# A change to a kernel

A Trainium2 kernel in raw Bass. Each change is traced through the code before it is run; then its result is given, and at the end why.

## The inputs

From the reference program:

~~~python
kernel_name = 'mk_decoder_postln_d1_seqx_r4_542f23'
~~~

The reference program's inputs, by name, type and shape:

~~~text
x: float32 [8, 512, 256]
ctx_1024: float32 [8, 512, 256]
L0_attn_Wqkv: float32 [256, 768]
L0_attn_Wout: float32 [256, 256]
L0_xattn_w_q: float32 [256, 256]
L0_xattn_b_q: float32 [256]
L0_xattn_w_k: float32 [256, 256]
L0_xattn_b_k: float32 [256]
L0_xattn_w_v: float32 [256, 256]
L0_xattn_b_v: float32 [256]
L0_xattn_w_o: float32 [256, 256]
L0_xattn_b_o: float32 [256]
L0_ffn_gate_w: float32 [8, 256]
L0_ffn_we_gate: float32 [8, 256, 256]
L0_ffn_we_up: float32 [8, 256, 256]
L0_ffn_we_down: float32 [8, 256, 256]
L0_ffn_ws_gate: float32 [512, 256]
L0_ffn_ws_up: float32 [512, 256]
L0_ffn_ws_down: float32 [256, 512]
~~~

## The kernel

This version passes the check below. Parts that the changes do not touch are left out, as marked.

~~~python
import concourse.bass as bass
from concourse import mybir
from contextlib import ExitStack
import numpy as np
F32 = mybir.dt.float32
F32R = mybir.dt.float32r
ALU = mybir.AluOpType
ACT = mybir.ActivationFunctionType
AX = mybir.AxisListType
P = 128
B, T, D = 8, 512, 256
H, HD = 16, 16
TT = T // P
FC = D // P
HG = 4
NG = H // HG
HM = H // FC
# ... lines 18 to 23 stand in the diff
EPS = 1e-5
SIDE = 64
NPROD = 3 * HD
HI, LO = 0, 1
SLOTS = 4
WCOL = {n: i * D for i, n in enumerate(("q", "k", "v", "w0", "cq", "ck", "cv", "w1"))}
NW = len(WCOL) * D
FIRST, SECOND = 0, 1
# ... lines 32 to 48 stand in the diff
       "ot0": TT, "ot1": TT, "nm0": NG, "nm1": NG, "x": 1, "c": 1}
ORDER = [task for half in (FIRST, SECOND) for s in sorted(TASKS[half]) for task in TASKS[half][s]
         if task[0] in PER and task[0] not in ("x", "c")]
assert len(ORDER) % 2 == 0
SPLIT = ("q", "k", "ck", "cq", "xt", "nt0", "nt1", "nm0", "nm1", "x", "c")
def exists(b):
    return not isinstance(b, int) or 0 <= b < B
def upto(kind, b, n):
    return b * PER[kind] + n + 1
def wait_alone(eng, s, value, met, least):
# ... lines 59 to 65 stand in the diff
        def sem(name):
            return ctx.enter_context(nc.semaphore(name))
        w = sb("w", [P, 2, FC, NW], F32R)
        ident = sb("ident", [P, P])
        trig = sb("trig", [P, 2, T])
        bcol = sb("bcol", [P, 3, FC])
        bo = sb("bo", [P, D])
        xin = sb("xin", [P, TT, D])
        raw = sb("raw", [P, FC, T])
        xf = sb("xf", [P, 2, FC, T], F32R)
        cf = sb("cf", [P, 2, FC, T], F32R)
        nf = cf
        ot = sb("ot", [P, NG, T])
        on = sb("on", [P, TT, D])
        res = sb("res", [P, TT, D])
        rot = res[:, :, :].rearrange("p (a u) d -> p a (u d)", a=2)
        cosq = sb("cosq", [P, 2, T])
        stage = sb("stage", [P, FC, SLOTS, T], F32R)
        qk = sb("qk", [P, 2, H // 2, T], F32R)
        va = sb("va", [P, 2, TT, H, 2 * HD])
        prob = sb("prob", [P, 2, HG, T])
        nm = sb("nm", [P, 2, HG * TT])
        mst = sb("mst", [HG * TT, 2, 2, P], F32R)
        rden = sb("rden", [P, TT, H])
        x1 = sb("x1", [P, TT, D])
        x1b = sb("x1b", [P, TT, D])
# ... lines 92 to 98 left out
        ps_sc = ctx.enter_context(nc.psum_tensor("ps_sc", [P, NSC, T], F32))
        ps_max = ctx.enter_context(nc.psum_tensor("ps_max", [P, NMX, T], F32))
        ps_out = ctx.enter_context(nc.psum_tensor("ps_out", [P, T], F32))
        ps_job = ctx.enter_context(nc.psum_tensor("ps_job", [P, 2, T], F32))
        x2_rows = x2[0:B * T, :].rearrange("(i t p) d -> i p t d", t=TT, p=P)
        raw_w = [sem("raw_w0"), sem("raw_w1")]
        w_hi, w_ready, consts = sem("w_hi"), sem("w_ready"), sem("consts")
        consts_dma = sem("consts_dma")
        in_sem = {n: sem(f"{n}_in") for n in ("x", "c", "xin")}
        job_done = {k: sem(f"{k}_done") for k in PER if k not in ("x", "c")}
        read = {k: sem(f"{k}_read") for k in job_done}
        hi_done = {k: sem(f"{k}_hi") for k in SPLIT}
        lo_done = {k: sem(f"{k}_lo") if k in ("q", "k", "x", "c") else read[k] for k in SPLIT}
# ... lines 112 to 118 stand in the diff
        mrow_in = [[sem(f"mrow_in{a}{g}") for g in range(2)] for a in range(2)]
        rden_done, stat_done, mv_done, var_done, rstd_done, ln_done = (
            [sem(f"{n}{a}") for a in range(2)] for n in ("rden", "stat", "mv", "var", "rstd", "ln"))
        x1b_done, x2_out, cleared = sem("x1b_done"), sem("x2_out"), sem("cleared")
# ... lines 123 to 128 stand in the diff
                return a if exists(a[1]) else None
            cur = one(half, k)
            nxt = one(SECOND, k) if half == FIRST else one(FIRST, k + 1)
            h, p, prv = half, k, None
            while prv is None and not (isinstance(p, int) and p < -1):
                h, p = (SECOND, p - 1) if h == FIRST else (FIRST, p)
                prv = one(h, p)
            return cur, nxt, prv
        def unfinished(h, k):
            return exists(k if h == SECOND else k - 2)
        def every_period(eng, half):
            for k in (-1, 0, 1):
                half(FIRST, k)
                half(SECOND, k)
            with eng.Fori(2, B - 1) as k:
                half(FIRST, k)
                half(SECOND, k)
            for k in (B - 1, B, B + 1):
                half(FIRST, k)
                half(SECOND, k)
        def bank(kind, n):
            return ps_job[:, [t[:2] for t in ORDER].index((kind, n)) % 2, :]
        def maxima_of(s, cur, nxt):
            inst, first = (cur, TT * (s + LEAD)) if s + LEAD < STEPS else (nxt, TT * (s + LEAD - STEPS))
            return [(inst, n) for n in range(first, first + TT)] if inst else []
        def wait_done(eng, s, kind, b, n):
            if exists(b):
                eng.wait_ge(s, upto(kind, b, n))
        def place_of(n):
            g, u, i = n // (HG * TT), n // TT % HG, n % TT
# ... lines 159 to 161 left out
        def staged_w(a):
            return prob[:, :, :, :].rearrange("p a h t -> p (a h t)").rearrange("p (f n) -> p f n", f=FC)[:, :, columns(a)]
        @block.sync
        def _(sp):
            for a in (SELF, CROSS):
                sp.dma_start(staged_w(a), w_att[:, :, columns(a)]).then_inc(raw_w[a], 16)
            sp.dma_start(trig[:, :, :], tables).then_inc(consts_dma, 16)
            sp.dma_start(bcol[:, :, :], b_cols).then_inc(consts_dma, 16)
            sp.dma_start(bo[:, :], bo_rows).then_inc(consts_dma, 16)
            def mrows(a, b, g):
                sp.wait_ge(read[f"nm{a}"], upto(f"nm{a}", b, g))
                for part in (HI, LO):
                    for par in range(2):
                        row, of = SIDE * par + NPROD + part, slice(2 * TT * par, 2 * TT * par + 2 * TT)
                        sp.dma_start(
                            qk[row:row + 1, 0, 2 * g:2 * g + 2, :].rearrange("o h (c q) -> o (h c) q", q=P).bitcast(F32),
                            mst[of, g % 2, part, :].bitcast(F32)).then_inc(mrow_in[a][g % 2], 16)
            def stack(inst, before, g):
                a, b = inst
                m, rows = g // 2, slice(64 * (g % 2), 64 * (g % 2) + 64)
# ... lines 182 to 202 stand in the diff
                                         src.rearrange("(h y d) t -> y d h t", y=2, d=HD)[par]).then_inc(stack_in[a][g], 16)
            spare_rows = [rows[B * T:, :].rearrange("(k p a) d -> k p a d", k=B, p=SPARE_P) for rows in (sums, x2)]
            shares = slots_x.rearrange("g p t d -> (g p t) d").rearrange("(k p a) d -> k p a d", k=B, p=P)
            def load(name, dst, src, b, ready):
                if ready is not None:
                    wait_alone(sp, *ready, consts_dma, 48)
                sp.dma_start(dst, src[b, :, :, :]).then_inc(in_sem[name], 16)
            def half(h, k):
                cur, nxt, prv = instances(h, k)
                last = cur or prv
                if h == SECOND and isinstance(k, int) and k == -1:
                    sp.wait_ge(consts, 6)
                    sp.wait_ge(w_hi, 1)
                    sp.wait_ge(w_ready, 1)
                if cur:
                    stack(cur, prv, NG - 1)
                if h == FIRST:
                    if exists(k + 1):
                        load("x", raw[:, :, :], xT, k + 1, (lo_done["c"], upto("c", k - 1, 0)) if exists(k - 1) else None)
                    if exists(k):
                        load("xin", xin[:, :, :], x, k, (read["w0"], upto("w0", k - 1, 1)) if exists(k - 1) else None)
# ... lines 224 to 239 stand in the diff
                        sp.dma_start(shares[k, :, :, :], zeros[:, :].unsqueeze(1).to_broadcast([P, CLEAR, ROW])) \
                            .then_inc(cleared, 16)
# ... lines 242 to 248 stand in the diff
                        stack(nxt, last, s // TT - 1)
            every_period(sp, half)
            sp.wait_ge(x2_out, B * 16)
            sp.wait_ge(cleared, 3 * B * 16)
        @block.gpsimd
        def _(pool):
            nc.gpsimd.memset(ident[:, :], 0.0).then_inc(consts, 1)
            pool.wait_ge(consts, 1)
            nc.gpsimd.affine_select(out=ident[:, :], in_=ident[:, :], compare_op=ALU.not_equal, fill=1.0,
                                    base=0, pattern=[[-1, P]], channel_multiplier=1).then_inc(consts, 1)
# ... lines 259 to 264 left out
            def split_lo(kind, b, n, out, value, high):
                pool.wait_ge(hi_done[kind], upto(kind, b, n))
                nc.gpsimd.tensor_tensor(out, value, high.bitcast(F32), ALU.subtract).then_inc(lo_done[kind], 1)
            def half(h, k):
                for s in range(STEPS):
                    for kind, n, b in tasks(h, s, k):
                        if kind in ("q", "k"):
                            c = 0 if kind == "q" else 1
                            pool.wait_ge(read[kind], upto(kind, b, n))
                            nc.gpsimd.tensor_tensor(rot[:, c, :], rot[:, c, :], trig[:, 1, :], ALU.mult) \
                                .then_inc(sin_done[kind], 1)
                            pool.wait_ge(sin_done[kind], upto(kind, b, n))
                            nc.gpsimd.tensor_tensor(cosq[:, c, :], cosq[:, c, :], rot[:, c, :], ALU.add) \
                                .then_inc(roped[kind], 1)
                        if kind in ("qf", "kf"):
                            c = 0 if kind == "qf" else 1
                            split_lo(kind[0], b, n, stage[:, n, 2 * c + LO, :], cosq[:, c, :], stage[:, n, 2 * c, :])
                        if kind == "x":
                            split_lo("x", b, 0, xf[:, LO, :, :], raw[:, :, :], xf[:, HI, :, :])
                        if kind == "c":
                            split_lo("c", b, 0, cf[:, LO, :, :], raw[:, :, :], cf[:, HI, :, :])
                        if kind in ("w0", "w1"):
# ... lines 287 to 290 left out
                            pool.wait_ge(var_done[a], upto(kind, b, n))
                            nc.gpsimd.tensor_tensor(rstd[:, at, :], rstd[:, at, :], mhalf[:, at, :], ALU.pow) \
                                .then_inc(rstd_done[a], 1)
                        if kind == "x1b":
                            pool.wait_ge(ln_done[SELF], b * TT + TT)
                            wait_done(pool, read["w1"], "w1", b - 1, 1)
                            for t in range(TT):
                                nc.gpsimd.tensor_tensor(x1b[:, t, :], x1[:, t, :], bo[:, :], ALU.add) \
                                    .then_inc(x1b_done, 1)
            every_period(pool, half)
        @block.scalar
        def _(act):
            act.wait_ge(consts, 5)
            nc.scalar.activation(qk[96:P, 1, :, :].rearrange("p h t -> p (h t)"), one[96:P, :].to_broadcast([P - 96, H // 2 * T]),
                                 ACT.Copy).then_inc(w_hi, 1)
            for a in (SELF, CROSS):
                act.wait_ge(raw_w[a], 16)
                nc.scalar.activation(w[:, HI, :, columns(a)], staged_w(a), ACT.Copy).then_inc(w_hi, 1)
            act.wait_ge(consts_dma, 48)
            def split_hi(kind, b, n, out, value, bias=None):
                if kind in job_done and kind not in ("q", "k"):
                    act.wait_ge(job_done[kind], upto(kind, b, n))
                if bias is None:
                    ins = nc.scalar.activation(out, value, ACT.Copy)
                else:
                    ins = nc.scalar.activation(out, value, ACT.Identity, bias=bias)
                ins.then_inc(hi_done[kind], 1)
            def mrow_wait(inst, g):
                a, b = inst
                act.wait_ge(mrow_in[a][g % 2], b * 128 + (g // 2) * 64 + 64)
            def head_outputs(inst, before, g):
                a, b = inst
                act.wait_ge(pv_done[a], b * STEPS + TT * g + TT)
# ... lines 324 to 336 stand in the diff
                    a = SELF if kind == "v" else CROSS
                    if exists(b - 1):
                        act.wait_ge(pv_done[a], (b - 1) * STEPS + STEPS)
                    act.wait_ge(job_done[kind], upto(kind, b, n))
                    nc.scalar.activation(va[:, a, 2 * n:2 * n + 2, :, 0:HD],
                                         bank(kind, n).rearrange("p (t h d) -> p t h d", t=2, h=H),
                                         ACT.Copy).then_inc(read[kind], 1)
                if kind == "x":
                    act.wait_ge(in_sem["x"], b * 16 + 16)
                    wait_done(act, job_done["cq"], "cq", b - 2, 1)
                    split_hi("x", b, 0, xf[:, HI, :, :], raw[:, :, :])
                if kind == "c":
                    act.wait_ge(in_sem["c"], b * 16 + 16)
                    wait_done(act, job_done["w0"], "w0", b, 1)
                    split_hi("c", b, 0, cf[:, HI, :, :], raw[:, :, :])
                if kind == "ck":
                    act.wait_ge(self_out[n], (b + 1 if exists(b + 1) else b) * 16 + 16)
                    split_hi(kind, b, n, stage[:, n, 2, :], bank(kind, n), bcol[:, 1, n:n + 1])
                if kind == "cq":
                    act.wait_ge(self_out[n], (b + 1 if exists(b + 1) else b) * 16 + 16)
                    split_hi(kind, b, n, stage[:, n, 0, :], bank(kind, n), bcol[:, 0, n:n + 1])
                if kind == "nt1":
                    wait_done(act, job_done["cv"], "cv", b + 1, 1)
                    split_hi(kind, b, n, nf[:, HI, n, :], bank(kind, n), bcol[:, 2, n:n + 1])
                if kind == "nt0":
                    wait_done(act, job_done["w1"], "w1", b - 2, 1)
                    split_hi(kind, b, n, nf[:, HI, n, :], bank(kind, n))
# ... lines 364 to 387 stand in the diff
                            if j == 0:
                                if s >= 2:
                                    act.wait_ge(pv_done[a], b * STEPS + s - 1)
                                elif prv:
                                    act.wait_ge(pv_done[prv[0]], prv[1] * STEPS + STEPS - 1 + s)
                            nc.scalar.activation(prob[:, s % 2, j, :], ps_sc[:, (HG * s + j) % NSC, :],
                                                 ACT.Exp, scale=HD ** -0.5).then_inc(exp_done[a], 1)
                    if s == 0 and unfinished(h, k):
                        head_outputs(prv, older, NG - 1)
                    if cur and s % TT == 0 and s:
                        head_outputs(cur, prv, s // TT - 1)
            every_period(act, half)
        @block.vector
        def _(dve):
            nc.vector.memset(qk[32:SIDE, 1, :, :].bitcast(F32), 1.0).then_inc(w_ready, 1)
            for a in (SELF, CROSS):
                dve.wait_ge(w_hi, 2 + a)
                nc.vector.tensor_tensor(w[:, LO, :, columns(a)], staged_w(a), w[:, HI, :, columns(a)].bitcast(F32),
# ... lines 406 to 408 left out
            def split_lo(kind, b, n, out, high, bias=None, value=None):
                value = bank(kind, n) if value is None else value
                dve.wait_ge(hi_done[kind], upto(kind, b, n))
# ... lines 412 to 417 left out
            def maximum(inst, before, n):
                (a, b), g = inst, n // (HG * TT)
# ... lines 420 to 422 left out
                if n % (HG * TT) == 0:
                    if g >= 2:
                        dve.wait_ge(job_done[f"nm{a}"], upto(f"nm{a}", b, g - 2))
                    elif before:
                        dve.wait_ge(job_done[f"nm{before[0]}"], upto(f"nm{before[0]}", before[1], g + 2))
                nc.vector.tensor_reduce(nm[:, g % 2, r:r + 1], ps_max[:, n % NMX, :], axis=AX.X, op=ALU.max,
                                        negate=True).then_inc(max_done[a], 1)
            def task(kind, n, b):
                if kind in ("q", "k"):
                    c = 0 if kind == "q" else 1
                    if n:
                        dve.wait_ge(lo_done[kind], upto(kind, b, n - 1))
                    elif exists(b - 1):
                        dve.wait_ge(lo_done[kind], upto(kind, b - 1, 1))
                    if n == 0 and exists(b - 3):
                        dve.wait_ge(x2_out, (b - 3) * 16 + 16)
                    if n == 0 and exists(b - 2):
                        dve.wait_ge(ln_done[SELF], (b - 2) * TT + TT)
                    dve.wait_ge(job_done[kind], upto(kind, b, n))
# ... lines 442 to 454 left out
                if kind in ("nm0", "nm1"):
                    split_lo(kind, b, n, mst[:, n % 2, LO, :], mst[:, n % 2, HI, :],
                             value=bank(kind, n)[0:HG * TT, 0:P])
                if kind in ("ot0", "ot1"):
                    a = int(kind[2])
                    heads = bank(kind, n).rearrange("p (h e) -> p h e", h=H)
                    if n == 0:
                        wait_done(dve, job_done["nt1"] if a == SELF else job_done["nt0"],
                                  "nt1" if a == SELF else "nt0", b - 2 if a == SELF else
                                  (b + 1 if exists(b + 1) else b), 1)
                    dve.wait_ge(job_done[kind], upto(kind, b, n))
                    nc.vector.reciprocal(rden[:, n, :], heads[:, :, HD]).then_inc(rden_done[a], 1)
                    dve.wait_ge(rden_done[a], upto(kind, b, n))
# ... lines 468 to 470 left out
                if kind in ("w0", "w1"):
                    a, at = int(kind[1]), slice(2 * n, 2 * n + 2)
                    if a == SELF:
                        dve.wait_ge(in_sem["xin"], b * 16 + 16)
                        wait_done(dve, roped["k"], "k", b + 1, 1)
                        if not exists(b + 1) and n == 0 and exists(b - 2):
                            dve.wait_ge(x2_out, (b - 2) * 16 + 16)
                    else:
                        dve.wait_ge(x1b_done, b * TT + 2 * n + 2)
                        if n == 0:
                            dve.wait_ge(ln_done[SELF], (b + 1 if exists(b + 1) else b) * TT + TT)
                        if n == 0 and not exists(b + 1) and exists(b - 1):
                            dve.wait_ge(x2_out, (b - 1) * 16 + 16)
                    dve.wait_ge(job_done[kind], upto(kind, b, n))
                    nc.vector.tensor_tensor(res[:, at, :], bank(kind, n).rearrange("p (t n) -> p t n", t=2),
                                            (x1b if a else xin)[:, at, :], ALU.add).then_inc(read[kind], 1)
                    dve.wait_ge(read[kind], upto(kind, b, n))
# ... lines 488 to 492 left out
                if kind in ("ln0", "ln1"):
                    a = int(kind[2])
                    if a == SELF:
                        wait_done(dve, job_done["xt"], "xt", b - 1, 1)
                        if exists(b - 1):
                            dve.wait_ge(x1b_done, (b - 1) * TT + TT)
                    for t in range(TT):
                        dve.wait_ge(rstd_done[a], b * 2 + t // 2 + 1)
                        nc.vector.tensor_scalar((res if a else x1)[:, t, :], res[:, t, :], mv[:, t, 0:1],
                                                rstd[:, t, :], ALU.subtract, ALU.mult).then_inc(ln_done[a], 1)
            def half(h, k):
# ... lines 504 to 512 stand in the diff
            every_period(dve, half)
        @block.tensor
        def _(pe):
            pe.wait_ge(w_ready, 2)
            pe.wait_ge(consts, 6)
            pe.wait_ge(w_hi, 1)
            def products(out, pairs):
                parts = [(a, b) for a, b in ((HI, HI), (HI, LO), (LO, HI))]
                for n, (l, r) in enumerate(pairs):
                    for k, (a, b) in enumerate(parts):
# ... lines 523 to 525 left out
            def free_bank(kind, n, k):
                at = [t[:2] for t in ORDER].index((kind, n)) - 2
                while True:
                    prev, m, off = ORDER[at % len(ORDER)]
                    b = k + off if at >= 0 else k - 1 + off
                    if exists(b):
# ... lines 532 to 535 left out
                pe.wait_ge(read[prev], upto(prev, b, m))
            def by_feature(kind, n, src):
                c = WCOL[kind] + P * n
                return products(bank(kind, n), [(lambda a, f=f: w[:, a, f, c:c + P], lambda b, f=f: src[:, b, f, :])
                                                for f in range(FC)])
            def by_token(kind, n, src):
                c = WCOL[kind]
                for part in range(2):
                    t = P * (2 * n + part)
                    ins = products(bank(kind, n)[:, D * part:D * part + D],
                                   [(lambda a, f=f: src[:, a, f, t:t + P], lambda b, f=f: w[:, b, f, c:c + D])
                                    for f in range(FC)])
                return ins
            def turn(kind, n, src):
                for t in range(TT):
                    ins = nc.tensor.transpose(bank(kind, n)[:, P * t:P * t + P], src[:, t, P * n:P * n + P], ident[:, :])
                return ins
            def job(kind, n, b, k):
                free_bank(kind, n, k)
                if kind in ("q", "k", "v"):
                    pe.wait_ge(lo_done["x"], upto("x", b, 0))
                    ins = (by_token if kind == "v" else by_feature)(kind, n, xf)
                elif kind in ("ck", "cv"):
                    pe.wait_ge(lo_done["c"], upto("c", b, 0))
                    ins = (by_token if kind == "cv" else by_feature)(kind, n, cf)
                elif kind == "cq":
                    pe.wait_ge(lo_done["xt"], upto("xt", b, 1))
                    ins = by_feature(kind, n, xf)
                elif kind in ("ot0", "ot1"):
                    pe.wait_ge(oev_done[int(kind[2])], b * NG + NG)
                    for g in range(NG):
                        ins = nc.tensor.transpose(bank(kind, n)[:, P * g:P * g + P], ot[:, g, P * n:P * n + P], ident[:, :])
                elif kind in ("nt0", "nt1"):
                    a = kind[2]
                    pe.wait_ge(read[f"ot{a}"], upto(f"ot{a}", b, TT - 1))
                    ins = turn(kind, n, on)
                elif kind in ("w0", "w1"):
                    a = kind[1]
                    pe.wait_ge(lo_done[f"nt{a}"], upto(f"nt{a}", b, 1))
                    ins = by_token(kind, n, nf)
                elif kind == "xt":
                    pe.wait_ge(ln_done[SELF], b * TT + TT)
                    ins = turn(kind, n, x1)
                else:
                    a = int(kind[2])
                    pe.wait_ge(max_done[a], b * NMAX + (n + 1) * HG * TT)
                    ins = nc.tensor.transpose(bank(kind, n)[0:HG * TT, 0:P], nm[:, n % 2, :], ident[:, :])
                ins.then_inc(job_done[kind], 1)
            def scores_max(inst, before, n):
                (a, b), g = inst, n // (HG * TT)
                par, pair, c = place_of(n)
                rows = slice(SIDE * par, SIDE * par + NPROD)
# ... lines 588 to 591 left out
                elif before:
                    pe.wait_ge(max_done[before[0]], before[1] * NMAX + NMAX)
                nc.tensor.matmul(ps_max[:, n % NMX, :], qk[rows, 0, pair, P * c:P * c + P], qk[rows, 1, pair, :],
                                 start=True, stop=True).then_inc(smax_done[a], 1)
            def scores(inst, before, s, j):
                (a, b), g, c = inst, s // TT, s % TT
                h, n = HG * g + j, HG * s + j
                if n >= NSC:
                    pe.wait_ge(exp_done[a], b * NMAX + n - NSC + 1)
                elif before:
# ... lines 602 to 604 left out
                rows = slice(SIDE * (h % 2), SIDE * (h % 2) + NPROD + 2)
                nc.tensor.matmul(ps_sc[:, n % NSC, :], qk[rows, 1, h // 2, P * c:P * c + P], qk[rows, 0, h // 2, :],
                                 start=True, stop=True).then_inc(st_done[a], 1)
            def head_outputs(inst, before, s):
                (a, b), g, c = inst, s // TT, s % TT
                pe.wait_ge(exp_done[a], b * NMAX + HG * s + HG)
                if s == 0:
                    v = "cv" if a else "v"
                    pe.wait_ge(read[v], upto(v, b, 1))
                if c == 0:
                    if g:
                        pe.wait_ge(oev_done[a], b * NG + g)
                    elif before:
                        pe.wait_ge(oev_done[before[0]], before[1] * NG + NG)
                for j in range(HG):
                    ins = nc.tensor.matmul(ps_out[32 * j:32 * j + 32, :], va[:, a, c, HG * g + j, :],
# ... lines 621 to 623 left out
            def half(h, k):
                cur, nxt, prv = instances(h, k)
                if h == FIRST and isinstance(k, int) and k == 0:
                    pe.wait_ge(w_ready, 5)
                for s in range(STEPS):
                    ahead = [(inst, prv if inst is cur else cur or prv, n) for inst, n in maxima_of(s, cur, nxt)]
                    for j in range(HG):
                        if j == PV_AT:
                            if s == 0 and unfinished(h, k):
                                head_outputs(prv, None, STEPS - 1)
                            if s and cur:
                                head_outputs(cur, prv, s - 1)
                        if cur:
# ... lines 637 to 646 stand in the diff
EXPERTS = list(range(NE, NE + NSHARED)) + list(range(NE))
NX = len(EXPERTS)
I = 256
IC = I // P
CAP = -(-5 * B * T * 2 // (4 * NE))
PLACES = NE * CAP
CH = 256
CT = CH // P
NCH = CAP // CH
CHUNKS = NE * NCH
CLEAR = PLACES // (B * P)
assert CAP % CH == 0 and NE % 2 == 0 and NCH >= 4
# ... lines 659 to 663 left out
TOKENS = B * T
ROW_W, ROW_N = D, D + NE
ROW = D + 2 * NE
# ... lines 667 to 676 left out
SPARE_A = CAP // (B * SPARE_P)
def moe_phase(nc, x2, slots_x, sums, w_moe, w_gate, index, numbers, out):
    with ExitStack() as ctx:
        def sb(name, shape, dt=F32):
            return ctx.enter_context(nc.sbuf_tensor(name, shape, dt))
        def sem(name):
            return ctx.enter_context(nc.semaphore(name))
        w1 = sb("we1", [P, 2, 3, FC, I], F32R)
        wraw = sb("weraw", [P, 2, 3, FC, I])
        wg = sb("wg", [P, 2, FC, NE], F32R)
        wgraw = sb("wgraw", [P, FC, NE])
        ident = sb("ident2", [P, P])
        before = sb("before", [P, P], BF16)
# ... lines 690 to 720 left out
        with nc.sbuf_tensor("we", [P, 3, 2, 3, FC, I], F32R) as shared_room:
            w0, w2, w3 = (shared_room[:, k, :, :, :, :] for k in range(3))
# ... lines 723 to 731 left out
        w_in = [sem("w_in0"), sem("w_in1")]
        wg_in, idx_in = sem("wg_in"), sem("idx_in")
        w_hi, w_lo, consts, ready = sem("we_hi"), sem("we_lo"), sem("consts2"), sem("ready")
        x_in = [sem(f"x2_in{q}") for q in range(HELD)]
        xt_done, xhi_done, xlo_done = sem("xt2_done"), sem("xhi_done"), sem("xlo_done")
        logits_done, shift_done, exp_done, step_done, cnt_done = (
            sem("logits_done"), sem("shift_done"), sem("rexp_done"), sem("step_done"), sem("cnt_done"))
        gu_done, silu_done, h_done, hhi_done, hlo_done = (
            sem("gu_done"), sem("silu_done"), sem("h_done"), sem("hhi_done"), sem("hlo_done"))
        dn_done, ym_done = sem("dn_done"), sem("ym_done")
        sums_out = [sem("sums_out0"), sem("sums_out1")]
        scattered = [sem(f"scattered{q}") for q in range(HELD)]
        xs_in = [sem(f"xs_in{c}") for c in range(NCH)]
        picked = sem("picked")
        added = [sem(f"added{c}") for c in range(NCH)]
        even_in = [sem(f"even_in{s}") for s in range(3)]
        odd_in = [sem(f"odd_in{n}") for n in range(HELD)]
        both_done, total_done, moments_done, rstd_done, norm_done = (
            sem("both_done"), sem("total_done"), sem("moments_done"), sem("rstd2d"), sem("norm_done"))
        out_done = sem("out_done")
# ... lines 752 to 792 left out
        def _(sp):
            def load_block(i):
                sp.dma_start(xin[:, i % HELD, :, 0:D], odd_rows[i]).then_inc(x_in[i % HELD], 16)
# ... lines 796 to 817 left out
            def load_chunk(g, c):
                sp.dma_start(xs[:, c, :, :], slots_x[g]).then_inc(xs_in[c], 16)
# ... lines 820 to 837 left out
            def load_odd(n):
                sp.dma_start(xin[:, n % HELD, :, 0:D], odd_rows[JOBS[B + n][0]]).then_inc(odd_in[n % HELD], 16)
# ... lines 840 to 862 left out
        def _(pool):
# ... lines 864 to 868 left out
            nc.gpsimd.memset(xin[:, :, :, D:ROW], 0.0).then_inc(consts, 1)
# ... lines 870 to 900 left out
            def both(n):
                pool.wait_ge(even_in[n // 3], 16 * (2 if n // 3 == 2 else 3))
                pool.wait_ge(odd_in[n % HELD], 16 * (n // HELD + 1))
                nc.gpsimd.tensor_tensor(total(n), total(n), xin[:, n % HELD, :, 0:D], ALU.add).then_inc(both_done, 1)
# ... lines 905 to 922 left out
        def _(act):
            act.wait_ge(wg_in, 16)
            nc.scalar.activation(wg[:, HI, :, :], wgraw[:, :, :], ACT.Copy).then_inc(w_hi, 1)
            def split_hi(at, par, loaded):
                act.wait_ge(w_in[par], 16 * loaded)
                nc.scalar.activation(weights[at][:, HI, :, :, :].rearrange("p a f i -> p (a f i)"),
                                     wraw[:, par, :, :, :].rearrange("p a f i -> p (a f i)"),
                                     ACT.Copy).then_inc(w_hi, 1)
            def x_hi(i, f):
                act.wait_ge(xt_done, i * FC + f + 1)
                nc.scalar.activation(xf[:, i, HI, f, :], ps_t[:, 0, :], ACT.Copy).then_inc(xhi_done, 1)
# ... lines 934 to 945 left out
            def h_hi(j, c):
# ... lines 947 to 952 left out
                nc.scalar.activation(hf[:, j % 2, HI, c, :], h[:, c, :], ACT.Copy).then_inc(hhi_done, 1)
# ... lines 954 to 1046 left out
        def _(dve):
# ... lines 1048 to 1058 left out
            def x_lo(i, f):
                dve.wait_ge(xhi_done, i * FC + f + 1)
# ... lines 1061 to 1175 left out
            def chunk_lo(g, p):
                dve.wait_ge(xhi_done, TURNS + g + 1)
                x_part = xf[:, B - 2 + p, :, :, 0:CH]
                nc.vector.tensor_tensor(x_part[:, LO, :, :], ps_t[:, p, :].rearrange("p (f t) -> p f t", f=FC),
                                        x_part[:, HI, :, :].bitcast(F32), ALU.subtract).then_inc(xlo_done, 1)
            def chunk(kk, j):
# ... lines 1182 to 1190 left out
                nc.vector.tensor_tensor(hf[:, p, LO, :, 0:CH], h[:, p, :].rearrange("p (c t) -> p c t", c=IC),
                                        hf[:, p, HI, :, 0:CH].bitcast(F32), ALU.subtract).then_inc(hlo_done, 1)
# ... lines 1193 to 1228 left out
        def _(pe):
# ... lines 1230 to 1252 left out
            def gate_up(j, c):
                i, n = JOBS[j]
                for kind in range(2):
# ... lines 1256 to 1260 left out
                    products(ps_gu[:, 2 * c + kind, :],
                             [(lambda a, f=f: weights[n][:, a, kind, f, P * c:P * c + P], lambda b, f=f: xf[:, i, b, f, :])
                              for f in range(FC)]).then_inc(gu_done, 1)
# ... lines 1264 to 1280 left out
            def score(i):
                pe.wait_ge(xlo_done, i * FC + FC)
# ... lines 1283 to 1305 left out
            def chunk_turn(g, p, c, e):
# ... lines 1307 to 1312 left out
                for f in range(FC):
# ... lines 1314 to 1317 left out
            def chunk_down(g, p, at):
# ... lines 1319 to 1323 left out
                for t in range(CT):
                    ins = products(ps_dn[:, p, D * t:D * t + D],
# ... lines 1326 to 1328 left out
            def chunk(kk, j):
# ... lines 1330 to 1335 left out
                for kind in range(2):
                    pe.wait_ge(h_done if kind else silu_done, of_chunk(g - 2))
                    for c in range(IC):
                        ins = products(ps_gu[:, 2 * p + kind, CH * c:CH * c + CH],
                                       [(lambda a, f=f: weights[at][:, a, kind, f, P * c:P * c + P],
                                         lambda b, f=f: xf[:, B - 2 + p, b, f, 0:CH]) for f in range(FC)])
# ... lines 1342 to 1347 left out
                    gate_up(j, c)
                down(j - 1)
            chunk_turn(0, 0, 0, 0)
            down(LATE - 1)
            by_pairs(pe, CHUNKS, chunk, NCH)
            gate_up(LATE, 0)
            chunk_down(CHUNKS - 1, (CHUNKS - 1) % 2, 3)
            gate_up(LATE, 1)
            for j in range(LATE + 1, NJ):
                for c in range(IC):
# ... lines 1358 to 1368 stand in the diff
def layout(inp):
    f = {k: np.asarray(v) for k, v in inp.items()}
    def by_token(a):
        return np.ascontiguousarray(a.reshape(a.shape[0], TT, P, D).transpose(0, 2, 1, 3))
    def by_feature(a):
        return np.ascontiguousarray(a.transpose(0, 2, 1).reshape(a.shape[0], FC, P, T).transpose(0, 2, 1, 3))
    def col(b):
        return b.reshape(FC, P).transpose(1, 0)
    w_all = np.concatenate([f["L0_attn_Wqkv"], f["L0_attn_Wout"]]
                           + [f[f"L0_xattn_w_{n}"].T for n in ("q", "k", "v", "o")], axis=1)
    inv_freq = (1.0 / np.float32(10000.0) ** (np.arange(0, HD, 2, dtype=np.float32) / np.float32(HD))).astype(np.float32)
    angle = np.arange(T, dtype=np.float32)[None, :] * inv_freq[np.arange(P) % (HD // 2)][:, None]
    sign = np.where(np.arange(P) % 2 == 0, -1.0, 1.0).astype(np.float32)[:, None]
    def shared(a):
        return a.reshape(NSHARED, I, D)
    gate = np.concatenate([f["L0_ffn_we_gate"], shared(f["L0_ffn_ws_gate"])]).transpose(0, 2, 1)
    up = np.concatenate([f["L0_ffn_we_up"], shared(f["L0_ffn_ws_up"])]).transpose(0, 2, 1)
    down = np.concatenate([f["L0_ffn_we_down"].transpose(0, 2, 1), shared(f["L0_ffn_ws_down"].T)])
    w_moe = np.ascontiguousarray(np.stack([gate, up, down], axis=1).reshape(NX, 3, FC, P, I).transpose(0, 3, 1, 2, 4))
    return {
        "x": by_token(f["x"]), "xT": by_feature(f["x"]), "cT": by_feature(f["ctx_1024"]),
        "w_att": np.ascontiguousarray(w_all.reshape(FC, P, NW).transpose(1, 0, 2)),
        "tables": np.stack([np.cos(angle), np.sin(angle) * sign], axis=1).astype(np.float32),
        "b_cols": np.ascontiguousarray(np.stack([col(f[f"L0_xattn_b_{n}"]) for n in ("q", "k", "v")], axis=1)),
        "w_moe": w_moe, "w_gate": np.ascontiguousarray(f["L0_ffn_gate_w"].T.reshape(FC, P, NE).transpose(1, 0, 2)),
        "index": np.ascontiguousarray(np.broadcast_to(
            np.stack([np.arange(NE, dtype=np.float32) - NE, np.arange(NE, dtype=np.float32) * CAP])[:, None, :],
            (P, 2, TT, NE))),
        "numbers": np.concatenate([np.arange(TT) * P - TOKENS, np.arange(CAP // P) * P])
        .astype(np.float32)[None, :, None] + np.arange(P, dtype=np.float32)[:, None, None],
        "bo_rows": np.ascontiguousarray(np.broadcast_to(f["L0_xattn_b_o"], (P, D))),
    }
def kernel(**inputs):
# ... lines 1402 to 1406 left out
    out = nc.dram_tensor("out", [B, P, TT, D], F32, kind="ExternalOutput").ap()
    scratch = {n: nc.dram_tensor(n, s, F32, kind="Internal").ap() for n, s in SCRATCH.items()}
    program(nc, ap, scratch, out)
    r = run(nc, [arrays], core_ids=[0])
    got = np.asarray(r.results[0]["out"])
    return np.ascontiguousarray(got.transpose(0, 2, 1, 3).reshape(B, T, D))
~~~

## The check

Each version is built for the chip and then run in the instruction-level simulator with its race detector on. The run must end, and the outputs must be finite and agree with the reference within bounds. A version can fail by a data race, a semaphore race, a deadlock, NaN or inf, wrong values, a read of memory that it has not written, or a refusal by the build. The simulator fills memory that was never written with NaN and refuses most reads of bytes that still belong to an earlier tile.

## Change 1, to the kernel above

~~~diff
--- before.py
+++ after.py
@@ -18,6 +18,7 @@
 NSC, NMX = 2, 3
 LEAD = 7
 PV_AT = 2
+NM_AT = 1
 JOB_AT = 3
 STEPS = NG * TT
 NMAX = H * TT
@@ -32,17 +33,16 @@
 SELF, CROSS = 0, 1
 TASKS = {
     FIRST: {
-        0: [("cq", 0, -1), ("ck", 0, -1)], 1: [("nm0", 1, 0), ("ot1", 0, -2), ("cq", 1, -1)], 2: [("ot1", 1, -2)],
-        3: [("ot1", 2, -2), ("ck", 1, -1)], 4: [("ot1", 3, -2), ("cv", 0, -1)], 5: [("nm0", 2, 0), ("cv", 1, -1)],
-        7: [("nt1", 0, -2)], 8: [("nt1", 1, -2)], 9: [("nm0", 3, 0), ("w1", 0, -2)],
-        10: [("w1", 1, -2)], 11: [("x", 0, 1)], 12: [("ln1", 0, -2)], 13: [("nm1", 0, -1), ("x1b", 0, -1)],
+        0: [("ck", 0, -1)], 1: [("nm0", 1, 0), ("ot1", 0, -2)], 2: [("ot1", 1, -2), ("cq", 1, -1)],
+        3: [("ot1", 2, -2), ("ck", 1, -1)], 4: [("ot1", 3, -2), ("cv", 0, -1)], 5: [("nm0", 2, 0), ("cv", 1, -1)], 7: [("nt1", 0, -2)],
+        8: [("nt1", 1, -2)], 9: [("nm0", 3, 0), ("w1", 0, -2)], 10: [("w1", 1, -2)], 11: [("x", 0, 1)],
+        12: [("ln1", 0, -2)], 13: [("nm1", 0, -1), ("x1b", 0, -1)], 15: [("q", 0, 1)],
     },
     SECOND: {
-        0: [("q", 0, 1)], 1: [("nm1", 1, -1), ("ot0", 0, 0), ("k", 0, 1), ("qf", 0, 1)], 2: [("ot0", 1, 0)],
-        3: [("kf", 0, 1), ("ot0", 2, 0), ("q", 1, 1)], 4: [("k", 1, 1), ("qf", 1, 1), ("ot0", 3, 0)],
-        5: [("nm1", 2, -1), ("kf", 1, 1), ("v", 0, 1)], 6: [("nt0", 0, 0)], 7: [("nt0", 1, 0), ("v", 1, 1)],
-        8: [("w0", 0, 0)], 9: [("nm1", 3, -1), ("w0", 1, 0)], 11: [("ln0", 0, 0)], 12: [("c", 0, 0)],
-        13: [("nm0", 0, 1), ("xt", 0, 0)], 14: [("xt", 1, 0)],
+        0: [("qf", 0, 1), ("k", 0, 1)], 1: [("nm1", 1, -1), ("ot0", 0, 0)], 2: [("kf", 0, 1), ("ot0", 1, 0), ("q", 1, 1)],
+        3: [("ot0", 2, 0), ("k", 1, 1)], 4: [("qf", 1, 1), ("ot0", 3, 0)], 5: [("nm1", 2, -1), ("kf", 1, 1), ("v", 0, 1)],
+        6: [("nt0", 0, 0)], 7: [("nt0", 1, 0)], 8: [("w0", 0, 0)], 9: [("nm1", 3, -1), ("w0", 1, 0)], 10: [("v", 1, 1)],
+        11: [("ln0", 0, 0)], 12: [("xt", 0, 0), ("c", 0, 0)], 13: [("nm0", 0, 1), ("xt", 1, 0)], 15: [("cq", 0, 0)],
     },
 }
 PER = {"q": 2, "k": 2, "v": 2, "ck": 2, "cv": 2, "xt": 2, "cq": 2, "nt0": 2, "nt1": 2, "w0": 2, "w1": 2,
@@ -59,7 +59,7 @@
     value = value if isinstance(value, int) else eng.snap(eng.to_reg(value))
     eng.wait_ge(met, least)
     eng.wait_ge(s, value)
-def attention_phase(nc, x, xT, cT, w_att, tables, b_cols, bo_rows, x2, hbm_self, hbm_ck, hbm_cq, slots_x, sums):
+def attention_phase(nc, x, xT, cT, w_att, tables, b_cols, bo_rows, x2, hbm_self, hbm_cross, slots_x, sums):
     with ExitStack() as ctx:
         def sb(name, shape, dt=F32):
             return ctx.enter_context(nc.sbuf_tensor(name, shape, dt))
@@ -112,7 +112,7 @@
         sin_done = {k: sem(f"{k}_sin") for k in ("q", "k")}
         roped = {k: sem(f"{k}_roped") for k in ("q", "k")}
         self_out = [sem(f"self_out{m}") for m in range(FC)]
-        ck_out, cq_out = sem("ck_out"), sem("cq_out")
+        cross_out = [sem(f"cross_out{m}") for m in range(FC)]
         stack_in = [[sem(f"stack_in{a}{g}") for g in range(NG)] for a in range(2)]
         smax_done, max_done, st_done, exp_done, pv_done, oev_done = (
             [sem(f"{n}{a}") for a in range(2)] for n in ("smax", "max", "st", "exp", "pv", "oev"))
@@ -123,6 +123,10 @@
         block = ctx.enter_context(nc.Block())
         def tasks(half, s, k):
             return [(kind, n, k + off) for kind, n, off in TASKS[half].get(s, []) if exists(k + off)]
+        def former(half, s, k):
+            if s:
+                return tasks(half, s - 1, k)
+            return tasks(FIRST, STEPS - 1, k) if half == SECOND else tasks(SECOND, STEPS - 1, k - 1)
         def instances(half, k):
             def one(half, k):
                 a = (SELF, k) if half == FIRST else (CROSS, k - 1)
@@ -182,21 +186,12 @@
                 if before:
                     free = before[1] * NMAX + 4 * TT * (g + 1)
                     free = free if isinstance(free, int) else sp.snap(sp.to_reg(free))
-                if a == SELF:
-                    sp.wait_ge(self_out[m], b * 16 + 16)
-                else:
-                    out_c = b * 16 + 16
-                    out_c = out_c if isinstance(out_c, int) else sp.snap(sp.to_reg(out_c))
-                    sp.wait_ge(ck_out, out_c)
-                    sp.wait_ge(cq_out, out_c)
+                sp.wait_ge((cross_out if a else self_out)[m], b * 16 + 16)
                 if before:
                     sp.wait_ge(st_done[before[0]], free)
                 for r, (qp, kp) in enumerate(((HI, HI), (HI, LO), (LO, HI))):
                     for s, part in ((0, qp), (1, kp)):
-                        if a == SELF:
-                            src = hbm_self[m, rows, 2 * s + part, :]
-                        else:
-                            src = (hbm_ck if s else hbm_cq)[rows, m, part, :]
+                        src = (hbm_cross if a else hbm_self)[m, rows, 2 * s + part, :]
                         for par in range(2):
                             row = SIDE * par + HD * r
                             sp.dma_start(qk[row:row + HD, s, 2 * g:2 * g + 2, :].bitcast(F32),
@@ -224,16 +219,16 @@
                 elif exists(k):
                     load("c", raw[:, :, :], cT, k, (lo_done["x"], upto("x", k + 1 if exists(k + 1) else k, 0)))
                 for s in range(STEPS):
+                    if h == FIRST and s in (1, 6) and exists(k - 1):
+                        m = s // 6
+                        sp.wait_ge(lo_done["cq"], upto("cq", k - 1, m))
+                        sp.wait_ge(lo_done["ck"], upto("ck", k - 1, m))
+                        sp.dma_start(hbm_cross[m], stage[:, m, :, :].bitcast(F32)).then_inc(cross_out[m], 16)
                     for kind, n, b in tasks(h, s, k):
                         if kind in ("nm0", "nm1"):
                             mrows(int(kind[2]), b, n)
-                    if h == FIRST and s == 3 and exists(k - 1):
-                        sp.wait_ge(lo_done["ck"], upto("ck", k - 1, 1))
-                        sp.dma_start(hbm_ck, stage[:, :, 2:4, :].bitcast(F32)).then_inc(ck_out, 16)
-                        sp.wait_ge(lo_done["cq"], upto("cq", k - 1, 1))
-                        sp.dma_start(hbm_cq, stage[:, :, 0:2, :].bitcast(F32)).then_inc(cq_out, 16)
-                    if h == SECOND and s in (3, 5) and exists(k + 1):
-                        m = (s - 3) // 2
+                    if h == SECOND and s in (3, 7) and exists(k + 1):
+                        m = s // 7
                         sp.wait_ge(lo_done["k"], upto("k", k + 1, m))
                         sp.dma_start(hbm_self[m], stage[:, m, :, :].bitcast(F32)).then_inc(self_out[m], 16)
                     if h == FIRST and s == 10 and exists(k):
@@ -242,7 +237,7 @@
                         for rows in spare_rows:
                             sp.dma_start(rows[k, :, :, :], zeros[0:SPARE_P, 0:D].unsqueeze(1).to_broadcast([SPARE_P, SPARE_A, D])) \
                                 .then_inc(cleared, 16)
-                    if h == FIRST and s == 13 and exists(k - 2):
+                    if h == FIRST and s == 14 and exists(k - 2):
                         wait_alone(sp, ln_done[CROSS], (k - 2) * TT + TT, consts_dma, 48)
                         sp.dma_start(x2_rows[k - 2, :, :, :], res[:, :, :]).then_inc(x2_out, 16)
                     if nxt and s % TT == 0 and s:
@@ -324,13 +319,11 @@
                 if before:
                     act.wait_ge(job_done[f"ot{before[0]}"], before[1] * TT + TT)
                 nc.scalar.activation(ot[:, g, :], ps_out[:, :], ACT.Copy).then_inc(oev_done[a], 1)
-            def task(kind, n, b, cur, prv):
+            def task(kind, n, b):
                 if kind in ("qf", "kf"):
                     act.wait_ge(roped[kind[0]], upto(kind[0], b, n))
-                    if kind == "qf" and exists(b - 2):
-                        act.wait_ge(cq_out, (b - 2) * 16 + 16)
-                    if kind == "kf" and exists(b - 2):
-                        act.wait_ge(ck_out, (b - 2) * 16 + 16)
+                    if exists(b - 2):
+                        act.wait_ge(cross_out[n], (b - 2) * 16 + 16)
                     c = 0 if kind == "qf" else 1
                     split_hi(kind[0], b, n, stage[:, n, 2 * c, :], cosq[:, c, :])
                 if kind in ("v", "cv"):
@@ -364,24 +357,28 @@
                 if kind == "xt":
                     wait_done(act, job_done["v"], "v", b + 1, 1)
                     split_hi(kind, b, n, xf[:, HI, n, :], bank(kind, n))
-                if kind in ("nm0", "nm1"):
-                    a = int(kind[2])
-                    if n >= 2:
-                        mrow_wait((a, b), n - 2)
-                    elif n == 1 and prv:
-                        mrow_wait(prv, 3)
-                    elif n == 0 and (cur or prv):
-                        mrow_wait(cur or prv, 2)
-                    split_hi(kind, b, n, mst[:, n % 2, HI, :], bank(kind, n)[0:HG * TT, 0:P])
+            def rows_hi(kind, n, b, cur, prv):
+                if n >= 2:
+                    mrow_wait((int(kind[2]), b), n - 2)
+                elif n == 1 and prv:
+                    mrow_wait(prv, 3)
+                elif n == 0 and (cur or prv):
+                    mrow_wait(cur or prv, 2)
+                split_hi(kind, b, n, mst[:, n % 2, HI, :], bank(kind, n)[0:HG * TT, 0:P])
             def half(h, k):
                 cur, nxt, prv = instances(h, k)
                 if h == FIRST and isinstance(k, int) and k == 0:
                     act.wait_ge(w_ready, 5)
                 older = instances(prv[0], prv[1] + prv[0])[2] if prv else None
                 for s in range(STEPS):
-                    for kind, n, b in tasks(h, s - 1, k):
-                        task(kind, n, b, cur, prv)
+                    for kind, n, b in former(h, s, k):
+                        if kind not in ("nm0", "nm1"):
+                            task(kind, n, b)
                     for j in range(HG):
+                        if j == NM_AT + 1:
+                            for kind, n, b in tasks(h, s, k):
+                                if kind in ("nm0", "nm1"):
+                                    rows_hi(kind, n, b, cur, prv)
                         if cur:
                             a, b = cur
                             act.wait_ge(st_done[a], b * NMAX + HG * s + j + 1)
@@ -504,9 +501,14 @@
                 cur, nxt, prv = instances(h, k)
                 for s in range(STEPS):
                     turn = maxima_of(s, cur, nxt)
-                    for kind, n, b in tasks(h, s - 1, k):
-                        task(kind, n, b)
+                    for kind, n, b in former(h, s, k):
+                        if kind not in ("nm0", "nm1"):
+                            task(kind, n, b)
                     for j in range(HG):
+                        if j == NM_AT + 1:
+                            for kind, n, b in tasks(h, s, k):
+                                if kind in ("nm0", "nm1"):
+                                    task(kind, n, b)
                         if turn:
                             inst, n = turn[j]
                             maximum(inst, prv if inst is cur else cur or prv, n)
@@ -637,10 +639,9 @@
                             scores(cur, prv, s, j)
                         if ahead:
                             scores_max(*ahead[j])
-                        if j == JOB_AT:
-                            for kind, n, b in tasks(h, s, k):
-                                if kind in job_done:
-                                    job(kind, n, b, k)
+                        for kind, n, b in tasks(h, s, k):
+                            if kind in job_done and j == (NM_AT if kind in ("nm0", "nm1") else JOB_AT):
+                                job(kind, n, b, k)
             every_period(pe, half)
 NE = 8
 NSHARED = 2
@@ -1358,11 +1359,11 @@
                     gate_up(j, c)
                 down(j - 1)
             down(NJ - 1)
-SCRATCH = {"x2": [TOKENS + CAP, D], "hbm_self": [FC, P, SLOTS, T], "hbm_ck": [P, FC, 2, T], "hbm_cq": [P, FC, 2, T],
+SCRATCH = {"x2": [TOKENS + CAP, D], "hbm_self": [FC, P, SLOTS, T], "hbm_cross": [FC, P, SLOTS, T],
            "slots_x": [CHUNKS, P, CT, ROW], "sums": [TOKENS + CAP, D]}
 def program(nc, ap, scratch, out):
     attention_phase(nc, ap["x"], ap["xT"], ap["cT"], ap["w_att"], ap["tables"], ap["b_cols"], ap["bo_rows"],
-                    scratch["x2"], scratch["hbm_self"], scratch["hbm_ck"], scratch["hbm_cq"], scratch["slots_x"],
+                    scratch["x2"], scratch["hbm_self"], scratch["hbm_cross"], scratch["slots_x"],
                     scratch["sums"])
     moe_phase(nc, scratch["x2"], scratch["slots_x"], scratch["sums"], ap["w_moe"], ap["w_gate"], ap["index"],
               ap["numbers"], out)
~~~

### Trace

**Step 1. The hunks in order.**
- `NM_AT = 1` is new; it is the j at which the tensor queue issues nm jobs.
- `TASKS`: cq 0 moves to SECOND 15 (offset 0), cq 1 to FIRST 2, q 0 to FIRST 15. k 0, q 1, k 1, qf and kf move one or two steps earlier. v 1 moves to 10, xt to 12 and 13. This touches `ps_job` parity, xf, cf, rot/res, cosq and stage.
- `hbm_ck`/`hbm_cq` become `hbm_cross[FC, P, SLOTS, T]`; `ck_out`/`cq_out` become `cross_out[m]`.
- `former` gives the tasks of the preceding step across half and period edges.
- `stack` waits on one semaphore and reads `[m, rows, 2*s+part, :]`.
- SP: cross stores at FIRST 1 and 6, self stores at SECOND 3 and 7, x2 store at FIRST 14.
- ACT and DVE: nm work moves to j == 2 of its own step (`rows_hi`). qf/kf wait on `cross_out[n]`.
- PE: nm jobs at j 1, others at j 3. `SCRATCH` and the calls are renamed.

**Step 2. Bank order.** ORDER must match PE issue order. FIRST gives ck0, nm0 1, ot1 0, ot1 1, cq1, ot1 2, ck1, ot1 3, cv0, nm0 2, cv1, nt1 0, nt1 1, nm0 3, w1 0, w1 1, nm1 0, q0: 18. SECOND gives k0, nm1 1, ot0 0, ot0 1, q1, ot0 2, k1, ot0 3, nm1 2, v0, nt0 0, nt0 1, w0 0, nm1 3, w0 1, v1, xt0, nm0 0, xt1, cq0: 20. The total of 38 is even. In every step holding an nm, the nm comes first in the list, so issuing it at j 1 keeps list order.

No step holds three jobs, so the job two before always belongs to an earlier step, and ACT/DVE read it at the head of this step at the latest. Wrap: ck0 at FIRST k has at = -2, index 36, xt1 of k-1. nm0 1 has at = -1, index 37, cq0 with b = k-1+0, read at FIRST 0. These are the right instances.

**Step 3. Can the early nm hang?** PE waits `max_done` for `(n+1)*16`. With LEAD 7, group 0 of the next instance is reduced at steps 9 to 12 and nm 0 is at 13. Group 1 ends at step 0 (n 28..31), nm 1 at 1; group 2 ends at 4, nm 2 at 5; group 3 ends at 8, nm 3 at 9. All sixteen maxima precede the step.

PE in step s issues scores 0 and 1, then nm, then scores 2. ACT needs `st_done` for j 0 and 1, then `job_done` of nm, then exp 2. PE's score 2 needs only exp 0 (NSC = 2), and `scores_max` j 2 needs the maximum three earlier (NMX = 3). DVE waits ACT's `hi_done`, then goes on. `rows_hi` n=1 waits prv's row 3, issued by SP at step 9 of the half before. n=2 waits row 0, from the preceding half's 13; n=3 waits row 1, from step 1. n=0 at 13 waits cur's row 2, from step 5. There is no cycle.

**Step 4. Does `former` lose or double a task?** At SECOND 0 it returns FIRST 15, which is q0. At FIRST 0 it returns SECOND 15 of k-1, cq0 with b = k-1. Trip k=2 of the Fori handles b=1, whose PE job stood in the unrolled k=1. After the loop (2..6), k=7 handles b=6; k=8 handles b=7. At k=-1, b=-2 is dropped by `exists`. Each job has exactly one consumer. The kinds executed at step heads skip nm, and nm executes once at j == 2.

**Step 5. Stage reuse.** Per m: self b+1 is written in SECOND b, cross b in FIRST b+1. cq0 of b on ACT at FIRST 0 waits `self_out[0]` at `(b+1)*16+16`; that store is issued at SECOND 3 of period b. m=1: store at SECOND 7, after kf1 (list step 5, ACT at 6), while cq1 is handled at FIRST 3 and ck1 at 4. qf/kf of b wait `cross_out[n]` at `(b-2)*16+16`, the store at FIRST b-1. For b=7 the fallback value 128 is self 7's store.

The cross store waits lo of both cq and ck for m. With m=0 at SP step 1, ck0's PE job is at FIRST 0, finished by ACT/DVE at the head of 1. With m=1 at step 6, cq1 and ck1 end at 3 and 4. The stack at s=4 waits `cross_out[0]`, at s=12 `cross_out[1]`; both are issued earlier on the same queue.

**Step 6. Can the new store overwrite `hbm_cross` under an old read?** The skill page "DMA: Bandwidth & Descriptors" says that two DMAs on one engine are not ordered, so a semaphore chain is needed. The reads for cross k-2 feed matmuls of its maxima, which finish in SECOND 8 of k-1. `nm1 3` of that instance needs the full `max_done`. PE issues ck0 of k-1 later, and SP waits the lo of that job. The deciding `stack_in` wait in `scores_max` is in left-out lines 588 to 591; that block is unchanged. The same order holds for `hbm_self`. Successive increments of `cross_out[m]` are separated by `stack`'s own wait on SP.

Shapes: `stage[:, m, :, :]` is [P, 4, T], equal to `hbm_cross[m]`. Slots 0/1 are q and 2/3 are k, matching `2*s+part`.

**Step 7. rot aliases res; q0 is now earlier, x2's store later.** ln1 of k-2 is on DVE at 13, and SP stores x2 at 14 after `ln_done[CROSS]`. DVE handles q0 (b=k+1) at SECOND 0 and waits `x2_out` at `(b-3)*16+16`, exactly k-2. SP reaches 14 after step 13's mrows, which need only DVE's nm work at j 2. So the late store delays q0 but cannot race or deadlock. w0 writes res at 9 after `roped["k"]` of b+1, n=1; Pool takes q1 at 2 and k1 at 3. At the tail, w0 of b=7 waits x2_out of 5 and w1 of 7 waits that of 6.

**Step 8. xf and cf.** x of k+1 is handled on ACT at FIRST 12, after cq 1 of k-1 (`job_done["cq"]`, b-2). q0 at FIRST 15 waits `lo_done["x"]`. xt0/xt1 overwrite xf at SECOND 13 and 14, waiting `job_done["v"]` of b+1, n=1, whose job is at 10 on PE, after q1 and k1. cq0 at 15 waits xt lo n=1, produced at 14. x for k+2 comes only after cq1 in FIRST 2 of the next period.

xt0 at 12 needs ln0, which DVE does at the head of 12 with only Pool's rstd ahead. c of k overwrites cf after `job_done["w0"]`; cv and ck read it next period, and nt1 waits cv.

**Step 9. Pool, v and start.** The Pool order is q0 | qf0, k0 | kf0, q1 | k1 | qf1 | kf1. DVE's q1 waits lo of q0 and k1 waits lo of k0, each produced by then. v of k+1 waits full pv of k, finished at SECOND 0. At k=-1, q0 of b=0 uses the self weights behind `w_ready >= 2`. cq0 of b=0 comes after PE's `w_ready >= 5` at k=0. The constants' waits on DVE are in left-out lines and unchanged.

**Step 10. Weighing.** No printed line leaves an access unordered or a wait unmet. The riskiest new access is cq0's write to `stage[:, 0, 0, :]` right after the half edge. `act.wait_ge(self_out[n], (b + 1 if exists(b + 1) else b) * 16 + 16)` closes it; next comes q0 into rot, closed by the `x2_out` wait. The forecast is a pass, with the remaining doubt on the left-out lines and on orders through several semaphores.

Verdict before the run: it passes the check (chance of passing: 87 in 100).

### Result

The version passed the check. It also gave the right result on a Trainium2 chip.

## Why change 1 passed

A near version deadlocked:

~~~text
DeadlockException: Deadlock detected!
simulate(): machine quiescent with 24 timeline(s) still parked — deadlock:
  Core 0: ACT waits for PE, PE waits for ACT.
  The program has branches, so an instruction said to be still to come may never run.
  Core 0: ACT is stuck at I-1909 (Activation, kernel.py:321): ot1_done (Sem121) is 3 and must be >= 4. PE I-6887 (Matmult, kernel.py:569) adds 1 on each pass of its loop, and PE is stuck in that loop at I-7029; 15 more instructions would add to it.
  Core 0: PE is stuck at I-7029 (Matmult, kernel.py:622): oev0 (Sem180) is 8 and must be >= 9. ACT I-1909 (Activation, kernel.py:321) would add 1, but ACT is stuck at it; 7 more instruct
~~~

From that version to this one:

~~~diff
--- before.py
+++ after.py
@@ -34,6 +34,6 @@
 TASKS = {
     FIRST: {
-        0: [("ck", 0, -1)], 1: [("nm0", 1, 0), ("cq", 1, -1)], 2: [("ot1", 0, -2)], 3: [("ot1", 1, -2), ("ck", 1, -1)],
-        4: [("ot1", 2, -2), ("cv", 0, -1)], 5: [("nm0", 2, 0), ("ot1", 3, -2)], 6: [("cv", 1, -1)], 7: [("nt1", 0, -2)],
+        0: [("ck", 0, -1)], 1: [("nm0", 1, 0), ("ot1", 0, -2)], 2: [("ot1", 1, -2), ("cq", 1, -1)],
+        3: [("ot1", 2, -2), ("ck", 1, -1)], 4: [("ot1", 3, -2), ("cv", 0, -1)], 5: [("nm0", 2, 0), ("cv", 1, -1)], 7: [("nt1", 0, -2)],
         8: [("nt1", 1, -2)], 9: [("nm0", 3, 0), ("w1", 0, -2)], 10: [("w1", 1, -2)], 11: [("x", 0, 1)],
         12: [("ln1", 0, -2)], 13: [("nm1", 0, -1), ("x1b", 0, -1)], 15: [("q", 0, 1)],
~~~

It holds because all four `ot1` transposes are issued before the PE needs the `ot` buffer overwritten. At the end of step 4, ACT's `head_outputs(cur, prv, s // TT - 1)` copies `ps_out` into `ot`. It first waits `act.wait_ge(job_done[f"ot{before[0]}"], before[1] * TT + TT)`, that is, for every `ot1` job of the preceding instance. In step 5 at `PV_AT = 2`, the PE calls `head_outputs(cur, prv, s - 1)` with g=1, c=0 and waits `oev_done[a]` for that copy. Ordinary jobs are issued only at `JOB_AT = 3`. So `ot1` 3 must stand in step 4 or earlier, and here it is `4: [("ot1", 3, -2), ("cv", 0, -1)]`.

The near version lists `ot1` 3 in step 5, behind that PE wait. Its message fits k=2. ACT needs `ot1_done` 0*4+4 = 4 and sees 3. The PE needs `oev0` 2*4+1 = 9 and sees 8. ACT and PE wait for each other. The only differing lines are the ones that move `ot1`, `cq` 1 and `cv` 1. The rule comes from the code and the message. `ot0` 3 is safe in the same way at SECOND 4.

The trace in hindsight. The trace forecast the pass but never examined the tightest spot. Its deadlock search in step 3 covered only the moved nm jobs. No step compares `ot1` 3 with ACT's wait on `job_done[f"ot{before[0]}"]` and the PE's wait on `oev_done`, and step 10 names cq0's write as the riskiest access instead. One step is false: step 1 says that "qf and kf move one or two steps earlier". The diff moves k 0, q 1, k 1, `qf` 0 and `kf` 0 by one step each and leaves `qf` 1 at SECOND 4 and `kf` 1 at SECOND 5, where they stood. Step 8 is incomplete rather than false in "with only Pool's rstd ahead": `ln0` also waits `job_done["xt"]` and `x1b_done` of b-1, both met in earlier steps. The other counts hold on recount: 18 + 20 = 38 jobs, index 36 is xt1, and nm runs at steps 13, 1, 5 and 9. Step 6 rested on left-out lines in `scores_max`, and step 9 on left-out constants' waits. The simulator pass settles the inputs run there, and the chip result is reported as right.

To carry over. When a software-pipelined schedule moves jobs between steps, check for each job the last step and j at which it may be issued before its own queue blocks on a wait that another engine can meet only after that job; here `ot1` 3 had to precede `PV_AT` of step 5.
